# A change to a kernel

A Trainium2 kernel in raw Bass. Each change is traced through the code before it is run; then its result is given, and at the end why.

## The inputs

The reference program's inputs, by name, type and shape:

~~~text
x: float32 [8, 256, 128]
ctx_512: float32 [8, 1601, 64]
L0_xattn_Wk: float32 [128, 128]
L0_xattn_bk: float32 [128]
L0_xattn_Wq: float32 [128, 128]
L0_xattn_bq: float32 [128]
L0_xattn_Wv: float32 [128, 128]
L0_xattn_bv: float32 [128]
L0_xattn_Wck: float32 [64, 128]
L0_xattn_bck: float32 [128]
L0_xattn_Wcq: float32 [128, 128]
L0_xattn_bcq: float32 [128]
L0_xattn_Wcv: float32 [64, 128]
L0_xattn_bcv: float32 [128]
L0_xattn_Wp: float32 [128, 128]
L0_xattn_bp: float32 [128]
L0_ffn_kernel: float32 [128, 128]
L0_ffn_bias: float32 [128]
L0_ffn_a: float32 [128, 16]
L0_ffn_b: float32 [16, 128]
L1_xattn_ln1_g: float32 [128]
L1_xattn_ln1_b: float32 [128]
L1_xattn_ln2_g: float32 [128]
L1_xattn_ln2_b: float32 [128]
L1_xattn_a1_wq: float32 [16, 128, 32]
L1_xattn_a1_wk: float32 [16, 128, 32]
L1_xattn_a1_wv: float32 [16, 128, 32]
L1_xattn_a1_li1_w: float32 [512, 128]
L1_xattn_a1_li1_b: float32 [128]
L1_xattn_a1_lnx_g: float32 [128]
L1_xattn_a1_lnx_b: float32 [128]
L1_xattn_a1_lny_g: float32 [128]
L1_xattn_a1_lny_b: float32 [128]
L1_xattn_a1_ln3_g: float32 [128]
L1_xattn_a1_ln3_b: float32 [128]
L1_xattn_a1_li2_w: float32 [128, 512]
L1_xattn_a1_li2_b: float32 [512]
L1_xattn_a1_li3_w: float32 [512, 128]
L1_xattn_a1_li3_b: float32 [128]
L1_xattn_a2_wq: float32 [16, 128, 32]
L1_xattn_a2_wk: float32 [16, 64, 32]
L1_xattn_a2_wv: float32 [16, 64, 32]
L1_xattn_a2_li1_w: float32 [512, 128]
L1_xattn_a2_li1_b: float32 [128]
L1_xattn_a2_lnx_g: float32 [128]
L1_xattn_a2_lnx_b: float32 [128]
L1_xattn_a2_lny_g: float32 [64]
L1_xattn_a2_lny_b: float32 [64]
L1_xattn_a2_ln3_g: float32 [128]
L1_xattn_a2_ln3_b: float32 [128]
L1_xattn_a2_li2_w: float32 [128, 512]
L1_xattn_a2_li2_b: float32 [512]
L1_xattn_a2_li3_w: float32 [512, 128]
L1_xattn_a2_li3_b: float32 [128]
L1_ffn_W1: float32 [512, 128]
L1_ffn_b1: float32 [512]
L1_ffn_W2: float32 [128, 512]
L1_ffn_b2: float32 [128]
L2_xattn_Wq: float32 [128, 128]
L2_xattn_bq: float32 [128]
L2_xattn_Wk: float32 [64, 128]
L2_xattn_bk: float32 [128]
L2_xattn_Wv: float32 [64, 128]
L2_xattn_bv: float32 [128]
L2_ffn_w_shared_in: float32 [128, 256]
L2_ffn_w_shared_out: float32 [128, 128]
L2_ffn_w1_shared: float32 [128, 256]
L2_ffn_w2: float32 [8, 128, 128]
L2_ffn_w_gate: float32 [128, 8]
L2_ffn_gate_bias: float32 [8]
L3_xattn_Wq: float32 [128, 128]
L3_xattn_Wkv: float32 [256, 64]
L3_xattn_Wo: float32 [128, 128]
L3_ffn_w_gate: float32 [352, 128]
L3_ffn_w_up: float32 [352, 128]
L3_ffn_w_down: float32 [128, 352]
~~~

## The kernel

This version passes the check below. Parts that the changes do not touch are left out, as marked.

~~~python
from contextlib import ExitStack
import numpy as np
import concourse.bass as bass
from concourse import mybir
F32 = mybir.dt.float32
BF16 = mybir.dt.bfloat16
ALU = mybir.AluOpType
ACT = mybir.ActivationFunctionType
AX_X = mybir.AxisListType.X
RMAX = bass.bass_isa.ReduceOp.max
RADD = bass.bass_isa.ReduceOp.add
P = 128
B = 8
S = 256
QT = S // P
NT = B * QT
TOK = B * S
C = 128
CC = 64
LC = 1601
KT = -(-LC // P)
LCP = KT * P
# ... lines 23 to 32 left out
        sb = self.sb
# ... lines 34 to 43 left out
    def sb(self, name, shape, dt=F32, ctx=None):
        self.made += 1
        return (ctx or self.ctx).enter_context(self.nc.sbuf_tensor(f"{name}_{self.made}", shape, dt))
# ... lines 47 to 93 left out
def normalize(nc, k, src, dst, turns=()):
    n, c = NT, C
    with ExitStack() as ctx:
# ... lines 97 to 116 left out
        if turns:
# ... lines 118 to 125 left out
            def _(act):
                for q in range(NT // 4):
                    act.wait_ge(turned, q + 1)
                    for out, g, b in turns:
# ... lines 130 to 230 left out
def self_attention(nc, k, d, w, causal, scale, xq, xk, wq, wk, wv, qb, kb, vb, y):
# ... lines 232 to 236 left out
    plan = [("project", 0)]
    for u in range(4):
        plan.append(("values", u))
    late = []
    for s in range(nb + 2):
        for j in range(hb):
            h = (s - 2) * hb + j
            if j == 1:
                if 1 <= s <= nb:
                    plan.append(("max_turn", s - 1))
                if s < nb - 1:
                    plan.append(("project", s + 1))
            if s >= 2:
                plan.append(("scores", h))
            if s < nb:
                plan.append(("maxima", s * hb + j))
            if late:
                plan.append(late.pop(0))
            if s >= 2 and h >= 1:
                plan.append(("mask", h - 1))
                if h % hb == 0:
                    plan += [("weigh", h // hb - 1), ("take", h // hb - 1)]
                    late = [("turn", h // hb - 1)]
    plan += late + [("mask", H - 1), ("weigh", nb - 1), ("take", nb - 1), ("turn", nb - 1)]
    ring_steps = [s for s in plan if s[0] in ("project", "maxima", "max_turn")]
# ... lines 262 to 264 left out
    with ExitStack() as ctx:
        def sb(name, shape, dt=F32):
            return k.sb(name, shape, dt, ctx)
# ... lines 268 to 271 left out
        pr = sb("probs", [P, 2 * hb, keys])
# ... lines 273 to 282 left out
        s_full, exp_done, masked, pv_done, o_free, y_full, y_free, rden_ready, max_half, q_half, q2_part, y_half, \
            passed = sems(
            nc, ctx, "s_full", "exp_done", "masked", "pv_done", "o_free", "y_full", "y_free", "rden_ready",
# ... lines 286 to 329 left out
        def _(pe):
# ... lines 331 to 333 left out
            with pe.Fori(0, B) as b:
                for step in plan:
# ... lines 336 to 367 left out
                    elif kind == "scores":
# ... lines 369 to 382 left out
                    elif kind == "weigh":
# ... lines 384 to 389 left out
                        if causal:
                            for o, vh, i in heads:
                                pe.matmul(o, v[:, 0, vh], pr[:, i, 0:S], start=True, stop=True)
                            for o, vh, i in heads:
                                ins = pe.matmul(o[:, P:S], v[:, 1, vh], pr[:, i, S:S + P],
                                                start=False, stop=True, skip_group_check=True)
                        else:
                            for o, vh, i in heads:
                                pe.matmul(o, ones_col[:], pr[:, i, 0:S], start=True, stop=True)
                            for o, vh, i in heads:
                                pe.matmul(o, ones_col[:], pr[:, i, S:2 * S], start=False, stop=True,
# ... lines 401 to 408 left out
                        ins.then_inc(pv_done, 1)
                    elif kind == "turn":
# ... lines 411 to 416 left out
        def _(act):
            act.wait_ge(cleared, START + 2)
            with act.Fori(0, B) as b:
                for step in plan:
# ... lines 421 to 434 left out
                    elif kind == "scores":
                        act.wait_ge(s_full, START + H * b + n + 1)
                        act.wait_ge(pv_done, START + nb * b + max(n // hb - 1, 0))
                        act.activation(pr[:, n % (2 * hb), :], k.ps[:, 2 + n % 2, 0:keys], ACT.Exp,
                                       scale=scale).then_inc(exp_done, 1)
        @block.vector
        def _(dve):
# ... lines 442 to 444 left out
            with dve.Fori(0, B) as b:
                for step in plan:
# ... lines 447 to 466 left out
                    elif kind == "mask" and not causal:
                        i = n % (2 * hb)
                        dve.wait_ge(exp_done, START + H * b + n + 1)
                        dve.wait_ge(pv_done, START + nb * b + max(n // hb - 1, 0))
                        dve.tensor_tensor(pm[:, i, 0:P], pr[:, i, 0:P], mask[:, 0:P], ALU.mult).then_inc(masked, 1)
                        dve.tensor_tensor(pm[:, i, P:3 * P], pr[:, i, S:2 * S], mask[:, P:3 * P],
                                          ALU.mult).then_inc(masked, 1)
                    elif kind == "take":
                        dve.wait_ge(pv_done, START + nb * b + n + 1)
                        dve.wait_ge(y_full, START + nb * b + n)
                        dve.tensor_copy(ot[:], obank).then_inc(o_free, 1)
                    elif kind == "turn":
# ... lines 479 to 495 left out
def cross_attention(nc, k, split, nh, d, scale, ctx_t, q_in, wq, wk, wv, y, ctx_tokens=None):
# ... lines 497 to 523 left out
    turns = lambda g: [("q_turn", g)] + ([("k_turn", g, 0), ("k_turn", g, 1)] if split else [])
    nsplit = 7 if split else 5
    npm = 8 * hb
    def schedule():
        out = []
        def block(g, off, lo, hi):
            for s in turns(g):
                out.append((lo - 1, off, s))
            for n in range(npm):
                out.append((lo + (n + 0.5) * (hi - lo) / npm, off, ("maxima", g, n)))
            out.append((hi, off, ("place_max", g)))
            out.append((hi + 1, off, ("max_turn", g)))
        def queries(at, step):
            out.extend((at + 0.25 * n, 1, s) for n, s in enumerate(first))
            out.extend((at + 1 + step * n, 1, ("split", n)) for n in range(nsplit))
# ... lines 539 to 554 left out
    def plan(last, attend, search):
        out = [(-1 + (n + 1) / (nv + 1), 0, ("values", n)) for n in range(nv)]
        for n in range(ns + 1):
            if n < ns:
                out.append((n, 0, ("scores", n)))
            if n >= 1:
                out.append((n + (0.6 if apart else 0.45), 0, ("weigh", n - 1)))
                if n % gps == 0:
                    if apart:
                        out.append((n + 0.85, 0, ("sum", n // gps - 1)))
                    out.append((n + 0.9, 0, ("take", n // gps - 1)))
                    if n < ns:
                        out.append((n + 1.5, 0, ("turn", n // gps - 1)))
        out.append((0.5, -1, ("turn", no - 1)))
        out = sorted(out + schedule(), key=lambda e: e[0])
        return [(off, s) for _, off, s in out if (last, attend, search)[off + 1]]
# ... lines 571 to 578 left out
    offs = [off for off, s in plan(True, True, True) if s in use]
    assert offs == sorted(offs)
    KDT = BF16 if split else F32
    with ExitStack() as ctx:
        def sb(name, shape, dt=F32):
            return k.sb(name, shape, dt, ctx)
        ctx_a, ctx_b = sb("ctx_a", [P, LCP]), sb("ctx_b", [P, LCP])
        v = sb("v_cur", [P, KT, nh * vw])
        pr = sb("probs", [P, 2, 4 * S])
# ... lines 588 to 612 left out
        s_full, s_free, pv_done, o_free, y_full, y_free, rden_ready, y_half, neg_ready, max_placed, q_half, added, \
            summed, passed = sems(
            nc, ctx, "s_full", "s_free", "pv_done", "o_free", "y_full", "y_free", "rden_ready", "y_half",
# ... lines 616 to 632 left out
        def pair(u):
# ... lines 634 to 636 left out
        def iterations(eng, emit):
            emit(-1, plan(False, False, True))
            emit(0, plan(False, True, True))
            with eng.Fori(1, B - 1) as i:
                emit(i, plan(True, True, True))
            emit(B - 1, plan(True, True, False))
            emit(B, plan(True, False, False))
        @block.sync
        def _(sp):
# ... lines 646 to 653 left out
            def load_b(b):
# ... lines 655 to 659 left out
                if wv is None:
                    sp.wait_ge(pv_done, START + b * ns)
# ... lines 662 to 732 left out
        def _(pe):
            def emit(i0, steps):
                for off, step in steps:
# ... lines 736 to 773 left out
                    elif kind == "maxima":
                        n = step[2]
                        j, qt, (lo, hi) = n // 8, n // 4 % 2, CHUNKS[n % 4]
                        wait_others(pe, b, step, *turns(g))
# ... lines 778 to 800 left out
                    elif kind == "values":
# ... lines 802 to 807 left out
                        for i, (t, lo, hi) in enumerate(vuses[g]):
                            c = P * 2 * i if split else BANK * i
                            ins = pe.matmul(pair(g)[:, c:c + hi - lo], tokens[:, P * t:P * t + P], wv[:, lo:hi],
                                            start=True, stop=True)
                        ins.then_inc(s_full, 1)
                    elif kind == "scores":
# ... lines 814 to 821 left out
                        for i, t, h in squares:
                            m = min(P, LC - P * t)
                            o = pair(u)[0:m, S * i:S * i + S]
                            if split:
                                if h % 2 == 0:
                                    o = pair(u)[0:m, S * i:S * i + 2 * S].rearrange("p (j n) -> p j n", n=S)
# ... lines 828 to 834 left out
                    elif kind == "weigh":
# ... lines 836 to 841 left out
                        for i, t, h in squares:
                            m = min(P, LC - P * t)
                            r = pitch * (h % og)
                            ins = pe.matmul(obank[r:r + vw, 0:S], v[0:m, t, vw * h:vw * h + vw],
                                            pr[0:m, g % 2, S * i:S * i + S], start=(t == 0), stop=(t == KT - 1))
                        ins.then_inc(pv_done, 1)
# ... lines 848 to 853 left out
                    elif kind == "turn":
# ... lines 855 to 864 left out
        def _(act):
            def emit(i0, steps):
                for off, step in steps:
# ... lines 868 to 896 left out
                    elif kind == "values":
# ... lines 898 to 900 left out
                        if split:
                            src = pair(g)[:, 0:2 * P * n].rearrange("p (t c) -> p t c", c=2 * P)[:, :, 0:nh * vw]
                            dst = v[:, t:t + n, :]
                        else:
                            src = pair(g)[:, 0:BANK * n].rearrange("p (t c) -> p t c", c=BANK)[:, :, 0:nh * vw]
                            dst = v[:, t:t + n, :]
                        act.activation(dst, src, ACT.Copy).then_inc(s_free, 1)
                    elif kind == "scores":
                        u = nv + g
                        act.wait_ge(s_full, START + nsu * b + u + 1)
                        act.wait_ge(pv_done, START + ns * b + max(g - 1, 0))
# ... lines 912 to 916 left out
                        act.activation(pr[0:m, g % 2, 0:n], pair(u)[0:m, 0:n], ACT.Exp,
# ... lines 918 to 921 left out
        def _(dve):
            def emit(i0, steps):
                for off, step in steps:
# ... lines 925 to 974 left out
                        if n == 0:
                            dve.wait_ge(neg_ready, START + nb * b + max(g - 1, 0))
                        wait_produced(dve, b, step)
                        i = hb * qt + j
                        dve.tensor_reduce(mx[:, g % 2, i, n % 4:n % 4 + 1], ring(step)[:, 0:hi - lo], AX_X,
                                          ALU.max).then_inc(ring_free[use[step] % 2], 1)
                    elif kind == "place_max":
                        wait_consumed(dve, b, ("maxima", g, npm - 1))
                        wait_consumed(dve, b, ("maxima", g, npm - 2))
                        dve.tensor_reduce(negm[:, g, :], mx[:, g % 2, :, :], AX_X, ALU.max,
                                          negate=True).then_inc(neg_ready, 1)
                    elif kind == "weigh" and apart:
                        a, tiles, _ = group(g)
                        m = min(P, LC - P * tiles[-1])
                        dve.wait_ge(s_free, START + nsu * b + nv + g + 1)
                        o, p = acc[0:m, a % 2, :], pr[0:m, g % 2, :]
                        if g % gps == 0:
                            dve.tensor_copy(o, p).then_inc(added, 1)
                        else:
                            dve.wait_ge(added, START + ns * b + g)
                            dve.tensor_tensor(o, o, p, ALU.add).then_inc(added, 1)
                    elif kind == "take":
                        if apart:
                            dve.wait_ge(summed, START + no * b + g + 1)
                        else:
                            dve.wait_ge(pv_done, START + ns * b + gps * (g + 1))
                        dve.wait_ge(y_full, START + no * b + g)
                        dve.tensor_copy(ot[:], obank).then_inc(o_free, 1)
                    elif kind == "turn":
                        dve.wait_ge(y_full, START + no * b + g + 1)
                        yb = ybank[:, 0:S].rearrange("p (q j n) -> p q j n", q=QT, j=og)
                        if apart:
                            sums = ybank[:, S:2 * S].rearrange("p (q j n) -> p q j n", q=QT, j=og)[:, :, :, 0]
                        else:
                            sums = yb[:, :, :, d]
                        dve.reciprocal(rden[:], sums).then_inc(rden_ready, 1)
                        dve.wait_ge(rden_ready, START + no * b + g + 1)
                        for qt in range(QT):
                            o = y[:, bass.ds(QT * b + qt, 1), d * og * g:d * og * (g + 1)]
                            dve.tensor_tensor(
                                o.rearrange("p t (j n) -> p (t j) n", n=d), yb[:, qt, :, 0:d],
                                rden[:, qt, :].rearrange("p (j n) -> p j n", n=1).broadcast_to([P, og, d]),
                                ALU.mult).then_inc(y_half if qt == 0 else y_free, 1)
            dve.memset(q2[:], 0.0).then_inc(cleared, 1)
            dve.memset((q1 if split else qlo_t)[:], 0.0).then_inc(cleared, 1)
            dve.memset(obank, 0.0).then_inc(o_free, 1)
            dve.wait_ge(cleared, START + 2)
            iterations(dve, emit)
CH = -(-LC // 4)
CHUNKS = [(CH * c, min(CH * c + CH, LC)) for c in range(4)]
PIECES = 6
KPIECE = (0, 1, 0, 1, 2, 0)
QPIECE = (0, 0, 1, 1, 0, 2)
PROWS = 8 * PIECES
SROWS = PROWS + 2
GH = 8
GT = 4
NG = B * GT
PER = KT * GT
LEAD = 8
KT_IN = 16 * 2 * PIECES
def split_plan():
    slots = [(-80.0, ("qproj", 0))] + [(-70.0 + c, ("qproj", c)) for c in range(1, 4)]
    steps = [(-90.0, ("ctx", 0)), (-90.0, ("ctx", 1)), (-89.0, ("ones",)), (-74.0, ("qsplit", 0)), (-73.9, ("qsend", 0)),
             (-42.4, ("qsplit", 1)), (-42.3, ("qsend", 1))]
    for b in range(B):
        at = PER * (b - 1)
        if b >= 2:
            steps.append((at - 34, ("ctx", b)))
        slots += [(at - 22.5 + c, ("kproj", b, c)) for c in range(4)]
        steps += [(at - 17 + 2.4 * i, ("ksplit", b, i)) for i in range(4)]
        for a in range(GT):
            send = at - 7 + 8 * a - (1.5 * a + 2 if b == 0 else 0)
            steps += [(send + (0.65 if b else 0.1) * i, ("ksend", b, a, i)) for i in range(2 * PIECES)]
        slots += [(at + 9.5 + s, ("vproj", b, s)) for s in range(5)]
    for n in range(NG):
        lo = KT * (n - 1) - LEAD
        hi = lo + KT
        steps += [(lo + KT * (i + 0.5) / 32, ("max", n, i)) for i in range(32)]
        steps += [(hi, ("place", n)), (hi + 0.1, ("cut", n)), (hi + 4.6, ("negsend", n))]
# ... lines 1055 to 1061 stand in the diff
        plan += turns
        turns = []
# ... lines 1064 to 1079 stand in the diff
        if step[0] == "max":
            if skip:
                skip = False
                continue
            wide = len(ring) % 2 == 0 and step[2] < 31
            step = step + (2 if wide else 1,)
            skip = wide
        if step[0] in ("max", "turn"):
            ring[step] = len(ring)
        out.append(step)
    return out, slot, ring
def split_cross(nc, k, scale, ctx_t, xt, wq, bq, wk, wv, y):
    plan, slot, ring = split_plan()
    maxes = {}
    for s in plan:
        if s[0] == "max":
            maxes.setdefault(s[1], []).append(s)
    with ExitStack() as ctx:
        def sb(name, shape, dt=F32):
            return k.sb(name, shape, dt, ctx)
        ctx_s = sb("ctx_s", [P, 2, LC])
        kf = sb("kf", [P, LC])
        kp = [sb(f"k{i}", [P, LC], BF16) for i in range(3)]
        kt = sb("kt", [P, 2, GH, LC], BF16)
        qf = y.rearrange("p t c -> p (t c)")
# ... lines 1105 to 1111 stand in the diff
        pc = sb("max_pieces", [P, 2, QT, 8], BF16)
        sg = sb("max_rows", [8, 2, S], BF16)
        ring_full, free_pair, free_one, s_full, s_free, pv_done, taken, rden_ready, y_half, placed, cut = sems(
            nc, ctx, "ring_full", "free_pair", "free_one", "s_full", "s_free", "pv_done", "taken", "rden_ready",
            "y_half", "placed", "cut")
        ones_set, ones_in, o_clear, ctx_in0, ctx_in1, q_cut0, q_cut1, q_in0, q_in1, k_cut, neg_in0, neg_in1 = sems(
            nc, ctx, "ones_set", "ones_in", "o_clear", "ctx_in0", "ctx_in1", "q_cut0", "q_cut1", "q_in0", "q_in1",
            "k_cut", "neg_in0", "neg_in1")
        kt_in = [sems(nc, ctx, *[f"kt_in{u}_{a}" for a in range(GT)]) for u in range(2)]
        ring_free, q_cut = (free_pair, free_one), (q_cut0, q_cut1)
        ctx_in, q_in, neg_in = (ctx_in0, ctx_in1), (q_in0, q_in1), (neg_in0, neg_in1)
        QPART = (slice(0, BANK), slice(BANK, TOK))
        def wait(eng, sem, count):
            if count > 0:
                eng.wait_ge(sem, count)
        def spair(step):
            return k.ps[:, 2 * (slot[step] % 2):2 * (slot[step] % 2) + 2, :]
        def wait_filled(eng, step):
            eng.wait_ge(s_full, slot[step] + 1)
        def wait_drained(eng, step):
            eng.wait_ge(s_free, slot[step] + 1)
        def bank(step, i=0):
            return k.ps[:, 4 + i if ring[step] % 2 == 0 else 6, :]
        def freed(step):
            return ring_free[ring[step] % 2]
        def wait_ring_reuse(pe, step):
            wait(pe, freed(step), ring[step] // 2)
        def wait_ring(eng, step):
            eng.wait_ge(ring_full, ring[step] + 1)
        def wait_consumed(eng, *steps):
            for f in range(2):
                of = [ring[s] for s in steps if ring[s] % 2 == f]
                if of:
                    eng.wait_ge(ring_free[f], max(of) // 2 + 1)
        def item(n, i):
            qt, gg, c, j = i // 16, i // 8 % 2, i // 2 % 4, i % 2
            return j, 2 * (n % GT) + gg, S * (n // GT) + P * qt, min(CH * c, LC - CH)
        obank = k.ps[:, 7, 0:S]
        block = ctx.enter_context(nc.Block())
        @block.sync
        def _(sp):
            for step in plan:
                kind = step[0]
                if kind == "ctx":
                    b = step[1]
                    if b >= 2:
                        wait_filled(sp, ("vproj", b - 2, 4))
                    sp.dma_start(ctx_s[0:CC, b % 2, :], ctx_t[b]).then_inc(ctx_in[b % 2], 16)
                elif kind == "ones":
                    sp.wait_ge(ones_set, 2)
                    for j in range(2):
                        for u in range(2):
                            sp.dma_start(kt[CC * j + PROWS:CC * j + SROWS, u, :, :],
                                         kp[2][0:2 * GH, :]).then_inc(ones_in, 16)
                elif kind == "ksend":
                    b, a, i = step[1], step[2], step[3]
                    p, j = sorted(range(PIECES), key=lambda p: KPIECE[p])[i // 2], i % 2
                    if b >= 2 and i == 0:
                        wait_filled(sp, ("scores", PER * (b - 2) + KT * a + KT - 1))
                    sp.wait_ge(k_cut, 4 * b + (1, 3, 4)[KPIECE[p]])
                    rows = slice(CC * j + 16 * a, CC * j + 16 * a + 16)
                    sp.dma_start(kt[CC * j + 8 * p:CC * j + 8 * p + 8, b % 2, 2 * a:2 * a + 2, :],
                                 kp[KPIECE[p]][rows, :]).then_inc(kt_in[b % 2][a], 16)
                elif kind == "negsend":
                    n = step[1]
                    wait_drained(sp, ("neg", n))
                    for j in range(2):
                        sp.dma_start(qs[CC * j + PROWS:CC * j + SROWS, 2 * (n % GT):2 * (n % GT) + 2,
                                        S * (n // GT):S * (n // GT) + S],
                                     sg[4 * j:4 * j + 4, n % 2, :]).then_inc(neg_in[n % 2], 16)
        @block.tensor
        def _(pe):
            for step in plan:
                kind = step[0]
                if kind == "fill":
                    kind, of = step[1], step[1:]
                    pair = spair(of)
                    wait(pe, s_free, slot[of] - 1)
                    if kind == "qproj":
                        c = of[1]
                        pe.matmul(pair[:, 0, :], wq, xt[:, BANK * c:BANK * c + BANK], start=True,
                                  stop=True).then_inc(s_full, 1)
                    elif kind == "kproj":
                        b, c = of[1], of[2]
                        lo, hi = CHUNKS[c]
                        if b == 0 and c == 0:
                            pe.wait_ge(ones_set, 1)
                        pe.wait_ge(ctx_in[b % 2], 16 * (b // 2) + 16)
                        pe.matmul(pair[:, 0, 0:hi - lo], wk[0:R, :], ctx_s[0:R, b % 2, lo:hi], start=True,
                                  stop=True).then_inc(s_full, 1)
                    elif kind == "vproj":
                        b, s = of[1], of[2]
                        for i, t in enumerate(range(3 * s, min(3 * s + 3, KT))):
                            m = min(P, LC - P * t)
                            ins = pe.matmul(pair[0:m, 0, H * 9 * i:H * 9 * i + H * 9],
                                            ctx_s[0:R, b % 2, P * t:P * t + m], wv[0:R, :], start=True, stop=True)
                        ins.then_inc(s_full, 1)
                    elif kind == "neg":
                        n = of[1]
                        pe.wait_ge(cut, 2 * n + 2)
                        for qt in range(QT):
                            ins = pe.transpose(pair[:, 0, :].bitcast(BF16)[0:8, P * qt:P * qt + P],
                                               pc[:, n % 2, qt, :], k.identb[:])
                        ins.then_inc(s_full, 1)
                    else:
                        u = of[1]
                        n, t = u // KT, u % KT
                        b, a = n // GT, n % GT
                        m = min(P, LC - P * t)
                        if t == 0:
                            pe.wait_ge(neg_in[n % 2], 32 * (n // 2) + 32)
                        for jj in range(4):
                            j, g = jj % 2, 2 * a + jj // 2
                            rows = slice(CC * j, CC * j + SROWS)
                            ins = pe.matmul(pair[0:m, j, S * (jj // 2):S * (jj // 2) + S],
                                            kt[rows, b % 2, g, P * t:P * t + m], qs[rows, g, S * b:S * b + S],
                                            start=True, stop=True)
                        ins.then_inc(s_full, 1)
                elif kind == "max":
                    n, i0, count = step[1], step[2], step[3]
                    b, a = n // GT, n % GT
                    if i0 == 0:
                        pe.wait_ge(kt_in[b % 2][a], KT_IN * (b // 2) + KT_IN)
                        pe.wait_ge(q_in[0 if b < 2 else 1], 16 * 2 * PIECES)
                    wait_ring_reuse(pe, step)
                    for i in range(count):
                        j, g, tok, lo = item(n, i0 + i)
                        rows = slice(CC * j, CC * j + PROWS)
                        ins = pe.matmul(bank(step, i)[:, 0:CH], qs[rows, g, tok:tok + P],
                                        kt[rows, b % 2, g, lo:lo + CH], start=True, stop=True)
                    ins.then_inc(ring_full, 1)
                elif kind == "weigh":
                    u = step[1]
                    n, t = u // KT, u % KT
                    b, a = n // GT, n % GT
                    m = min(P, LC - P * t)
                    if t == 0:
                        if a == 0:
                            wait_drained(pe, ("vproj", b, 4))
                        if n == 0:
                            pe.wait_ge(o_clear, 1)
                        wait(pe, taken, n)
                    wait_drained(pe, ("scores", u))
                    for jj in range(4):
# ... lines 1256 to 1262 stand in the diff
                    pe.wait_ge(taken, n + 1)
                    wait_ring_reuse(pe, step)
                    for i in range(QT):
                        ins = pe.transpose(bank(step)[:, P * i:P * i + P], ot[:, P * i:P * i + P], k.ident[:])
                    ins.then_inc(ring_full, 1)
        @block.scalar
        def _(act):
            for step in plan:
                kind = step[0]
                if kind == "drain":
                    kind, of = step[1], step[1:]
                    pair = spair(of)
                    if kind == "qproj":
                        o = qf[:, BANK * of[1]:BANK * of[1] + BANK]
                        wait_filled(act, of)
                        if bq is None:
                            act.activation(o, pair[:, 0, :], ACT.Copy).then_inc(s_free, 1)
                        else:
                            act.activation(o, pair[:, 0, :], ACT.Identity, bias=bq).then_inc(s_free, 1)
                    elif kind == "kproj":
                        b, c = of[1], of[2]
                        lo, hi = CHUNKS[c]
                        wait(act, k_cut, 4 * b)
                        wait_filled(act, of)
                        act.activation(kf[:, lo:hi], pair[:, 0, 0:hi - lo], ACT.Copy).then_inc(s_free, 1)
                    elif kind == "vproj":
                        b, s = of[1], of[2]
                        tiles = range(3 * s, min(3 * s + 3, KT))
                        n, m = len(tiles), min(P, LC - P * tiles[-1])
                        wait(act, pv_done, PER * (b - 1))
                        wait_filled(act, of)
                        act.activation(v[0:m, b % 2, 3 * s:3 * s + n, :].rearrange("p t c -> p (t c)"),
                                       pair[0:m, 0, 0:H * 9 * n], ACT.Copy).then_inc(s_free, 1)
                    elif kind == "neg":
                        n = of[1]
                        wait(act, neg_in[n % 2], 32 * (n // 2))
                        wait_filled(act, of)
                        act.activation(sg[:, n % 2, :], pair[:, 0, :].bitcast(BF16)[0:8, 0:S],
                                       ACT.Copy).then_inc(s_free, 1)
# ... lines 1302 to 1310 stand in the diff
                    for piece, cuts in ((0, 1), (1, 3), (2, 4)):
                        act.wait_ge(q_cut[part], cuts)
                        for p in range(PIECES):
                            if QPIECE[p] == piece:
                                for j in range(2):
                                    act.dma_start(qs[CC * j + 8 * p:CC * j + 8 * p + 8, :, QPART[part]],
                                                  qp[piece][CC * j:CC * j + CC, QPART[part]]).then_inc(q_in[part], 16)
                elif kind == "take":
                    n = step[1]
                    if n >= 1:
                        wait_ring(act, ("turn", n - 1))
                    act.wait_ge(pv_done, KT * (n + 1))
                    act.activation(ot[:], obank, ACT.Copy).then_inc(taken, 1)
        def split_queries(eng, part):
            o, done = QPART[part], q_cut[part]
            wait_drained(eng, ("qproj", 0 if part == 0 else 3))
            eng.tensor_copy(qp[0][:, o], qf[:, o]).then_inc(done, 1)
            eng.wait_ge(done, 1)
            eng.tensor_tensor(qf[:, o], qf[:, o], qp[0][:, o], ALU.subtract).then_inc(done, 1)
            eng.wait_ge(done, 2)
            eng.tensor_copy(qp[1][:, o], qf[:, o]).then_inc(done, 1)
            eng.wait_ge(done, 3)
            eng.tensor_tensor(qp[2][:, o], qf[:, o], qp[1][:, o], ALU.subtract).then_inc(done, 1)
        def split_keys(eng, b, i):
            if i == 0:
                wait_drained(eng, ("kproj", b, 3))
                if b:
                    for a in range(GT):
                        eng.wait_ge(kt_in[(b - 1) % 2][a], KT_IN * ((b - 1) // 2) + KT_IN)
                eng.tensor_copy(kp[0][:], kf[:]).then_inc(k_cut, 1)
            else:
                eng.wait_ge(k_cut, 4 * b + i)
                if i == 1:
                    eng.tensor_tensor(kf[:], kf[:], kp[0][:], ALU.subtract).then_inc(k_cut, 1)
                elif i == 2:
                    eng.tensor_copy(kp[1][:], kf[:]).then_inc(k_cut, 1)
                else:
                    if b == 0:
                        eng.wait_ge(ones_in, 16 * 4)
                    eng.tensor_tensor(kp[2][:], kf[:], kp[1][:], ALU.subtract).then_inc(k_cut, 1)
        @block.vector
        def _(dve):
            dve.memset(obank, 0.0).then_inc(o_clear, 1)
            for step in plan:
                kind = step[0]
                if kind == "qsplit" and step[1] == 0:
                    split_queries(dve, 0)
                elif kind == "ksplit" and step[1] == 0:
                    split_keys(dve, 0, step[2])
                elif kind == "max":
                    n, i0, count = step[1], step[2], step[3]
                    wait(dve, placed, n - 1)
                    wait_ring(dve, step)
                    if count == 2:
                        src = k.ps[:, 4:6, 0:CH]
                    else:
                        src = bank(step)[:, 0:CH].rearrange("p (a n) -> p a n", a=1)
                    dve.tensor_reduce(mx[:, n % 2, i0:i0 + count], src, AX_X, ALU.max).then_inc(freed(step), 1)
                elif kind == "place":
                    n = step[1]
                    wait_consumed(dve, *maxes[n])
                    wait(dve, cut, 2 * (n - 1))
                    dve.tensor_reduce(negm[:, n % 2, :].rearrange("p (q j) -> p q j", j=2),
                                      mx[:, n % 2, :].rearrange("p (q c j) -> p q j c", c=4, j=2), AX_X, ALU.max,
                                      negate=True).then_inc(placed, 1)
                elif kind == "turn":
                    n = step[1]
                    b, a = n // GT, n % GT
                    wait_ring(dve, step)
                    yb = bank(step)[:, 0:S].rearrange("p (q j n) -> p q j n", q=QT, j=4)
                    if n >= 1:
                        dve.wait_ge(y_half, n)
                        wait_consumed(dve, ("turn", n - 1))
                    dve.reciprocal(rden[:], yb[:, :, :, 8]).then_inc(rden_ready, 1)
                    dve.wait_ge(rden_ready, n + 1)
                    for qt in range(QT):
                        o = y[:, QT * b + qt, 32 * a:32 * a + 32].rearrange("p (j n) -> p j n", n=8)
                        r = rden[:, qt, :].rearrange("p (j n) -> p j n", n=1).broadcast_to([P, 4, 8])
                        dve.tensor_tensor(o, yb[:, qt, :, 0:8], r,
                                          ALU.mult).then_inc(y_half if qt == 0 else freed(step), 1)
        @block.gpsimd
        def _(pool):
            pool.memset(ctx_s[CC:R, :, :], 1.0).then_inc(ones_set, 1)
            pool.memset(kp[2][0:2 * GH, :], 1.0).then_inc(ones_set, 1)
            for step in plan:
# ... lines 1396 to 1451 left out
        sb = lambda name, shape: k.sb(name, shape, F32, ctx)
# ... lines 1453 to 1533 left out
def normalize_context(nc, k, ctx_tokens, g_col, b_col, out_t):
    with ExitStack() as ctx:
        sb = lambda name, shape: [k.sb(f"{name}{u}", shape, F32, ctx) for u in range(2)]
# ... lines 1537 to 1543 left out
        last = LC - LCP + P
        block = ctx.enter_context(nc.Block())
        @block.sync
        def _(sp):
            sp.wait_ge(padded, START + 3)
            with sp.Fori(0, B // 2) as i:
                for u in range(2):
# ... lines 1551 to 1554 left out
                    sp.dma_start(c[u][0:last, KT - 1, :], ctx_tokens[b][LCP - P:LC, :]).then_inc(c_in[u], 16)
# ... lines 1556 to 1631 left out
def route(nc, k, logits, w):
    E = 8
    with ExitStack() as ctx:
        sb = lambda name, shape: k.sb(name, shape, F32, ctx)
# ... lines 1636 to 1641 left out
        def _(dve):
# ... lines 1643 to 1650 left out
            for j in range(E):
                if j:
                    steps.append(lambda j=j: dve.tensor_tensor(
                        beat[:, :, 0:j], p[:, :, j:j + 1].broadcast_to([P, NT, j]), p[:, :, 0:j], ALU.is_gt))
                if j < E - 1:
                    steps.append(lambda j=j: dve.tensor_tensor(
                        beat[:, :, j + 1:E], p[:, :, j:j + 1].broadcast_to([P, NT, E - 1 - j]), p[:, :, j + 1:E],
                        ALU.is_ge))
                steps.append(lambda j=j: dve.memset(beat[:, :, j:j + 1], 0.0))
                steps.append(lambda: dve.tensor_tensor(rank[:], rank[:], beat[:], ALU.add))
            steps.append(lambda: dve.scalar_tensor_tensor(out=w, in0=rank[:], scalar=2.0, in1=p[:], op0=ALU.is_lt,
# ... lines 1662 to 1668 left out
        def _(act):
            act.wait_ge(dve_step, 2)
            act.activation(p[:], p[:], ACT.Exp).then_inc(exped, 1)
# ... lines 1672 to 1701 left out
def layer0(nc, k, a, xn):
    with ExitStack() as c0:
        sb = lambda name, shape, dt=F32: k.sb(name, shape, dt, c0)
# ... lines 1705 to 1725 left out
        at = sb("xa_t", [16, TOK])
# ... lines 1727 to 1730 left out
        linear_channels(nc, k, [(wa[:], xt, at, None, 16)], ACT.Copy)
        linear_tokens(nc, k, C, [(tile_of(xt), wf[:]), (tile_of(at), wb[:])], bf[:], **residual(k))
def mha_end(nc, k, a, p, x, y, xn, xt, big, xo):
    with ExitStack() as ctx:
        sb = lambda name, shape: k.sb(name, shape, F32, ctx)
# ... lines 1736 to 1755 left out
        sb = lambda name, shape, dt=F32: k.sb(name, shape, dt, c0)
# ... lines 1757 to 1799 left out
        sb = lambda name, shape, dt=F32: k.sb(name, shape, dt, c0)
# ... lines 1801 to 1814 left out
        sb = lambda name, shape, dt=F32: k.sb(name, shape, dt, c0)
# ... lines 1816 to 1825 left out
        sb = lambda name, shape, dt=F32: k.sb(name, shape, dt, c0)
# ... lines 1827 to 1843 left out
        sb = lambda name, shape, dt=F32: k.sb(name, shape, dt, c0)
# ... lines 1845 to 1852 left out
        sb = lambda name, shape, dt=F32: k.sb(name, shape, dt, c0)
# ... lines 1854 to 1949 left out
~~~

## The check

Each version is built for the chip and then run in the instruction-level simulator with its race detector on. The run must end, and the outputs must be finite and agree with the reference within bounds. A version can fail by a data race, a semaphore race, a deadlock, NaN or inf, wrong values, a read of memory that it has not written, or a refusal by the build. The simulator fills memory that was never written with NaN and refuses most reads of bytes that still belong to an earlier tile. The race detector takes semaphore waits and drains, with what follows from them, as order. Queue order serves between TensorE's matmuls and transposes, except in the row-tile case below; on another engine it does not order a compute instruction's write after an earlier compute instruction's read, whatever the distance. It also counts as data races, when nothing orders them, two engines on one PSUM bank and 32-partition quadrant, reads included; two matmuls from different row tiles of one tiling mode into one bank and quadrant; and two Pool instructions in which different Q7 cores both read or both write the same 16 partitions, the cores being counted from each operand's start partition. A wait on an engine's compute instruction covers its earlier compute instructions. Most reads of SBUF or PSUM bytes last written under another tensor's name are refused, padding included.

## Change 1, to the kernel above

~~~diff
--- before.py
+++ after.py
@@ -1055,7 +1055,7 @@
         slots.append((hi + 4.5, ("neg", n)))
     slots = sorted(slots + [(u, ("scores", u)) for u in range(NG * KT)], key=lambda e: e[0])
     steps.sort(key=lambda e: e[0])
-    plan, turns = [], []
+    plan, turns, held = [], [], []
     for i, (_, step) in enumerate(slots):
         until = slots[i + 1][0] - 1 if i + 1 < len(slots) else 1e9
         plan.append(("fill",) + step)
@@ -1064,16 +1064,19 @@
         while steps and steps[0][0] < until:
             plan.append(steps.pop(0)[1])
         if i >= 2 and slots[i - 2][1][0] == "scores":
-            u = slots[i - 2][1][1]
-            plan.append(("weigh", u))
-            if u % KT == KT - 1:
-                turns = [("turn", u // KT)]
+            held.append(slots[i - 2][1][1])
+            if len(held) == 2 or held[-1] % KT == KT - 1:
+                plan += [("weigh", u) for u in held]
+                if held[-1] % KT == KT - 1:
+                    turns = [("turn", held[-1] // KT)]
+                held = []
         if i:
             plan.append(("drain",) + slots[i - 1][1])
         if turns:
             plan.append(("take", turns[0][1]))
     last = NG * KT - 1
-    plan += [("weigh", last - 1), ("drain", "scores", last), ("weigh", last), ("take", NG - 1), ("turn", NG - 1)]
+    plan += [("weigh", u) for u in held or [last - 1]]
+    plan += [("drain", "scores", last), ("weigh", last), ("take", NG - 1), ("turn", NG - 1)]
     slot = {step: i for i, (_, step) in enumerate(slots)}
     out, ring, skip = [], {}, False
     for step in plan:
@@ -1105,7 +1108,7 @@
         qp = [sb(f"q{i}", [P, TOK], BF16) for i in range(3)]
         qs = sb("qs", [P, GH, TOK], BF16)
         v = sb("v_cur", [P, 2, KT, H * 9])
-        pr = sb("probs", [P, 3, 4 * S])
+        pr = sb("probs", [P, 4, 4 * S])
         ot = sb("ot", [P, S])
         rden = sb("rden", [P, QT, 4])
         mx, negm = sb("mx", [P, 2, 32]), sb("negm", [P, 2, 8])
@@ -1256,7 +1259,7 @@
                         j, h = jj % 2, 4 * a + jj
                         at = 2 * S * j + S * (jj // 2)
                         ins = pe.matmul(obank[32 * jj:32 * jj + 9, :], v[0:m, b % 2, t, 9 * h:9 * h + 9],
-                                        pr[0:m, u % 3, at:at + S], start=(t == 0), stop=(t == KT - 1))
+                                        pr[0:m, u % 4, at:at + S], start=(t == 0), stop=(t == KT - 1))
                     ins.then_inc(pv_done, 1)
                 elif kind == "turn":
                     n = step[1]
@@ -1302,9 +1305,9 @@
                     else:
                         u = of[1]
                         m = min(P, LC - P * (u % KT))
-                        wait(act, pv_done, u - 2)
+                        wait(act, pv_done, u - 3)
                         wait_filled(act, of)
-                        act.activation(pr[0:m, u % 3, :], pair[0:m].rearrange("p a n -> p (a n)"), ACT.Exp,
+                        act.activation(pr[0:m, u % 4, :], pair[0:m].rearrange("p a n -> p (a n)"), ACT.Exp,
                                        scale=scale).then_inc(s_free, 1)
                 elif kind == "qsend":
                     part = step[1]
~~~

### Trace

**Step 1. The hunks in order.**
- Hunk 1: `plan, turns, held = [], [], []` adds a Python list; no device object.
- Hunk 2: in `split_plan`, the `weigh` steps are collected in `held` and emitted in twos, or at a group's end. This moves PE's `weigh` steps in the plan, and with them the `pv_done` increments. `turns` is set at the flush.
- Hunk 2, tail: `plan += [("weigh", u) for u in held or [last - 1]]` replaces the fixed `("weigh", last - 1)`.
- Hunk 3: `pr` grows from `[P, 3, 4 * S]` to `[P, 4, 4 * S]`, fp32.
- Hunk 4: the PE read of `pr` uses `u % 4`.
- Hunk 5: ACT's wait becomes `pv_done, u - 3`, and its write uses `pr[0:m, u % 4, :]`.

**Step 2. Constants.** LC = 1601 and P = 128 give KT = 13. B = 8 and GT = 4 give NG = 32, PER = 52 and `last` = 415. Scores u runs from 0 to 415, with slot key u. Group n holds u = 13n to 13n + 12.

**Step 3. Pairing in the first group.** Question: do the flushes cover every u of a group? When slots[i-2] is scores 0, held = [0]. At scores 1, held = [0, 1], its length is 2, and both are emitted. The pairs are (0,1), (2,3), (4,5), (6,7), (8,9), (10,11). At scores 12, held = [12] and 12 % 13 = 12, so `held[-1] % KT == KT - 1` flushes it alone and sets turns = [("turn", 0)]. The list is empty when group 1 starts at u = 13. A slot that is not scores only skips the append and leaves `held` as it was. So an even index within a group waits in `held` and an odd index or index 12 flushes. Covered, as long as the loop reaches index 12 of the group.

**Step 4. Reuse of `pr`.** Question: can ACT overwrite a slot that PE still reads? For u = 4, ACT waits `pv_done` >= 1, which is weigh 0, the last reader of slot 0. For u = 200, it waits 197, so weighs 0 to 196 are done; 196 % 4 = 0 = 200 % 4. The weighs stay in ascending order on PE and each adds 1, so count u - 3 means weigh u - 4 is complete. The reading side has `wait_drained(pe, ("scores", u))`, and both index with `u % 4`. `wait(act, pv_done, u - 3)` closes it.

**Step 5. Can the later weighs starve a drain in mid-run?** Take u = 20 (group 1, index 7). With no other slot between them, PE issues fill 20, then the flush at slots[i-2] = 18 (index 5), giving weighs 17 and 18, and ACT's drain 19 follows. Drain 19 waits `pv_done` >= 16, that is weighs 0 to 15. Pair (15,16) is indices 2 and 3, flushed in the iteration of fill 18, earlier on PE. Weigh 18 needs drain 18, which ACT has earlier in the plan than drain 19; drain 18 needs weigh 14, flushed with 13 in the iteration of fill 16. Fill 20 waits `s_free` on `slot[of] - 1`, the drain two slots back, drain 18. Each dependency points backward in plan order, so no cycle forms here.

**Step 6. Group boundaries.** Weigh 13 has `wait(pe, taken, n)` with n = 1, so it needs take 0. Take 0 is appended in the iteration that flushes weigh 12. Weighs 13 and 14 come two scores iterations later, so take 0 stands earlier in ACT's order. Take 0 waits `pv_done` >= 13, which weigh 12 supplies. Turn 0 enters through `plan += turns` in the next iteration; its PE part waits `taken` >= 1, already ahead. `obank` is therefore read by ACT before PE starts to overwrite it.

**Step 7. The value buffer.** ACT's vproj drain waits `pv_done` >= PER * (b - 1). For b = 2 that is 52, a group's end (u = 51 has index 12). It is flushed in the iteration of the slot two after scores 51; vproj (2, 0) has key 52 + 9.5 = 61.5, later. Satisfied.

**Step 8. Space and operands.** `pr` grows by 4 * 256 * 4 = 4096 bytes per partition, to 16384. The function's visible tiles come to roughly 150 KB against about 208 KiB usable; the outer allocations are left out, so the whole total cannot be formed. Operand shapes and dtypes do not change apart from the slot index, so no new engine or memory rule is touched.

**Step 9. The end of the slot list.** Which slots come last? Neg 31: lo = 13 * 30 - 8 = 382, hi = 395, key 399.5. The last vproj is b = 7: at = 312, key 312 + 9.5 + 4 = 325.5. All kproj and qproj keys are lower. So the last three slots are scores 413, 414 and 415, and at the final i, slots[i-2] is scores 413.

**Step 10. What `held` contains there.** Group 31 begins at u = 403. The pairs are (403,404), (405,406), (407,408), (409,410), (411,412). Scores 413 has index 10: its length is 1 and 413 % 13 = 10, so nothing is flushed. The loop appends drain 414 and ends with held = [413].

**Step 11. The tail.** `held or [last - 1]` takes the non-empty list, so the first line emits weigh 413 only. The next line emits drain 415, weigh 415, take 31 and turn 31. Question: is weigh 414 emitted anywhere? In the loop it would need slots[i-2] = scores 414, which would need one more iteration. The `[last - 1]` alternative, which is 414, is used only when `held` is empty. Before the change the loop emitted 413 and the tail emitted 414 and 415; now 414 is in neither place.

**Step 12. Consequence on the engines.** `pv_done` has one source, `ins.then_inc(pv_done, 1)` in the `weigh` branch. There are 416 scores and 415 weighs, so its final value is 415. Drain 415 waits `pv_done` >= 412, met by weighs 0 to 411. Weigh 415 then runs and brings the count to 415. ACT's `take` for n = 31 does `act.wait_ge(pv_done, KT * (n + 1))`, which is 416, and it never arrives. PE's turn 31 waits `taken` >= 32, which only that take would raise. The DVE turn waits on `ring_full` from PE. ACT, PE and DVE all stop. Nothing later adds to `pv_done`.

**Step 13. Does something fail before?** The lost product for tile 11 of group 31 would also give wrong values, but take 31 is blocked before the group leaves PSUM. No unordered access was found in Steps 4 to 7, and the space growth is small against what is visible.

**Step 14. Weighing.** The certain fault, on every schedule, is the missing weigh 414: 415 increments against a wait for 416. The forecast is a hang at the final take of the cross-attention. A space refusal from unseen tiles is the only earlier possibility, and it is unlikely.

Verdict before the run: it deadlocks (chance of passing: 3 in 100).

### Result

The version deadlocked.

~~~text
DeadlockException: Deadlock detected!
simulate(): machine quiescent with 6 timeline(s) still parked — deadlock:
  The program has branches, so an instruction said to be still to come may never run.
  Core 0: ACT is stuck at I-10184 (Activation, kernel.py:1326): pv_done (Sem142) is 415 and must be >= 416. Everything found on this core that adds to it has run; PE I-8505 (Matmult, kernel.py:1261) is the last in program order.
  Core 0: SP is stuck at I-12834 (EventSemaphore, just before kernel.py:70): barrier_Pool_Activation_PE_DVE_SP_release (Sem97) is 0 and must be >= 1. PL I-12837 (EventSemaphore, just before kernel.py:58) would add 4, but comes 1 instruction after I-12836, where PL is stuck; 86 more instructions would add to it.
  Core 0: PE is stuck at I-8507 (EventSemaphore, just before kernel.py:1269): taken (Sem143) is 31 and must be >= 32. ACT I-10184 (Activation, kernel.py:1326) would add 1, but ACT is stuck at it.
  Core 0: DVE is stuck at I-12563 (EventSemaphore, just before kernel.py:1387): ring_full (Sem137) is 717 and must be >= 718. PE I-8509 (Matmult, kernel.py:1269) would add 1, but comes 2 instructions after I-8507, where PE is stuck.
  Core 0: PL is stuck at I-12836 (EventSemaphore, just before kernel.py:58): barrier_Pool_Activation_PE_DVE_SP_gather (Sem96) is 1 and must be >= 4. SP I-12859 (Drain, just after kernel.py:70) would add 1, but comes 4 instructions after I-12834, where SP is stuck; 346 more instructions would add to it.
~~~

## Trying a fix

Steps 11 and 12 found it: with weigh 414 lost, ACT's take stays at `pv_done` 415 against 416, PE at `taken` 31 against 32, and DVE at `ring_full` 717 against 718. The tail must emit both 413 and 414, in order, before drain 415.

~~~diff
--- before.py
+++ after.py
@@ -1076,5 +1076,5 @@
             plan.append(("take", turns[0][1]))
     last = NG * KT - 1
-    plan += [("weigh", u) for u in held or [last - 1]]
+    plan += [("weigh", u) for u in held + [last - 1]]
     plan += [("drain", "scores", last), ("weigh", last), ("take", NG - 1), ("turn", NG - 1)]
     slot = {step: i for i, (_, step) in enumerate(slots)}
~~~

The loop ends with `held` = [413], so the tail emits weighs 413, 414 and 415, and `pv_done` reaches 416. Drain 414 already stands earlier in ACT's plan and drain 415 needs only 412, so no cycle forms. The patch allocates nothing. The remaining risk is a fault in left-out code or a later stage that the deadlock kept from running; the waits on `pr` and `obank` show none. Chance of passing: 95 in 100.

The patched version passed the check.

The pass confirms that the missing weigh was the whole fault, with batching, the four-slot `pr` and the `u - 3` wait kept; nothing was run on a chip. The patch cures it and gives up nothing. "in order, before drain 415" asks too much: PE skips drain steps and drain 415 needs `pv_done` 412, so weigh 414 need not precede drain 415. The patch puts it before weigh 415, whose matmuls carry the group's `stop`. No run tested the hunks singly.

## Why change 1 failed

The deciding rule comes from the code: a wait for a count can end only if the program holds enough increments, and here each weigh supplies one. Before the change the tail named its next-to-last weigh unconditionally, whatever the loop had emitted. A chip would hang as well: the count cannot be reached, and the Trainium skill's page on debugging hangs names unsatisfiable semaphore waits as a cause of kernel hangs.

The trace in hindsight. The forecast of a deadlock was right. Steps 10 to 12 decided it, and they hold: the list left over at the loop's end, the weigh that the `or` drops, and the count that stays one short.

Step 8 rested on left-out allocations. The patched version keeps the four-slot `pr` and builds, which settles that doubt. Its pass also supports Steps 3 to 7 on pairing, slot reuse and group boundaries, though it tests them only together. Step 13 named a second effect, the lost product for tile 11 of group 31; the patched version does not have it, because weigh 414 is back.

To carry over. When a change batches steps of a software-pipelined plan, work out what the batch list holds when the loop ends and list every step that the tail emits. Then compare the number of increments with the largest count that any wait asks for.
